# A change to a kernel

A Trainium2 kernel in raw Bass. Each change is traced through the code before it is run; then its result is given, and at the end why.

## The inputs

From the reference program:

~~~python
kernel_name = 'mk_early_fusion_embed_d1_tok_img768_r4_f2aedc'
~~~

The reference program's inputs, by name, type and shape:

~~~text
x: float32 [16, 3, 96, 96]
x_txt: int32 [16, 128]
L0_tok_gamma: float32 [3840]
L0_tok_beta: float32 [3840]
L0_tok_W: float32 [3840, 192]
L0_tok_b: float32 [192]
L0_txt_color_W: float32 [4, 64]
L0_txt_shape_W: float32 [4, 64]
L0_txt_quantity_W: float32 [4, 64]
L0_txt_special_W: float32 [6, 192]
L0_attn_Wqkv: float32 [192, 576]
L0_attn_bqkv: float32 [576]
L0_attn_Wb1: float32 [192, 128]
L0_attn_Wb2: float32 [128, 60]
L0_attn_temperature: float32 [1]
L0_attn_Wproj: float32 [192, 192]
L0_attn_bproj: float32 [192]
L0_attn_ln_w: float32 [192]
L0_attn_ln_b: float32 [192]
L0_attn_mn_w: float32 [16]
L0_attn_mn_b: float32 [16]
L0_ffn_v_w: float32 [192]
L0_ffn_v_b: float32 []
L0_ffn_gate_w: float32 [192, 8]
L0_ffn_gate_b: float32 [8]
L0_ffn_w1: float32 [8, 192, 768]
L0_ffn_b1: float32 [8, 768]
L0_ffn_w2: float32 [8, 768, 192]
L0_ffn_b2: float32 [8, 192]
L0_ffn_out_w: float32 [2, 192]
L0_ffn_out_b: float32 [192]
L0_ffn_bk_scale: float32 [192]
~~~

## The kernel

This version passes the check below. Parts that the changes do not touch are left out, as marked.

~~~python
import concourse.bass as bass
from concourse import mybir
from contextlib import ExitStack
B, CH, IMG, PATCH = 16, 3, 96, 16
SIDE = IMG // PATCH
NI = SIDE * SIDE
NT = 128
L = NI + NT
D = 192
DH = D // 2
NH, HD = 12, 16
HH = NH // 2
# ... lines 13 to 17 left out
SHIFTS = 5
PDIM = PATCH * PATCH * CH * SHIFTS
WIN = PATCH + 2
KP = 2 * CH * WIN
NK = WIN // 2
PAIRS = B // 2
SLOTS = 3 * PAIRS
PC = 2 * L
PT = 128 * PAIRS
TILES = NE + (2 * B * L - NE) // 128
SROWS = TILES * 128
ROW = D + 2
PLANE = B * L
# ... lines 31 to 36 left out
for _name, _n in (("pe", D), ("ident", 128), ("causal", 128), ("icausal", NI), ("before", 128), ("blk", HH * VE),
                  ("hmask", HH), ("mult", NK), ("iota8", NE), ("valid", SLOTS), ("trash", 2 * SLOTS),
# ... lines 39 to 44 left out
    def done(self, ins):
        ins.then_inc(self.sem, 1)
        self.k += 1
# ... lines 48 to 54 left out
    def sync(self):
        value = self.base + self.k
        self.eng.wait_ge(self.sem, value if self.i is None else self.i * self.per + value)
def early_fusion_block(nc, a, out):
    F, BF = mybir.dt.float32, mybir.dt.bfloat16
    I32, U32 = mybir.dt.int32, mybir.dt.uint32
    ALU, ACT, AX = mybir.AluOpType, mybir.ActivationFunctionType, mybir.AxisListType
    ds = bass.ds
    sorted_rows = nc.dram_tensor("sorted_rows", (SROWS + 2 * PAIRS * 128, ROW), F, kind="Internal").ap()
    planes = nc.dram_tensor("planes", (2 * PLANE + 128, D), F, kind="Internal").ap()
    v_dram = nc.dram_tensor("v_dram", (B, L), F, kind="Internal").ap()
    g_dram = nc.dram_tensor("g_dram", (B, L, 2), F, kind="Internal").ap()
    ctx = ExitStack()
    with ctx:
        def sb(name, shape, dt=F):
            return ctx.enter_context(nc.sbuf_tensor(name, shape, dt))
        cst = sb("cst", [128, NCONST])
        def C(name, p=128):
            return cst[0:p, CW[name][0]:CW[name][1]]
        arena1 = sb("arena1", [128, NE * 2 * FF])
        xwin = arena1[0:KP, 0:NK * PT].rearrange("p (k n) -> p k n", k=NK)
        w1 = arena1[0:DH + 1, :].rearrange("p (h n) -> p h n", h=2)
        plane_in = arena1[:, 0:2 * SLOTS * D].rearrange("p (k s n) -> p k s n", k=2, n=D)
        arena2 = sb("arena2", [128, 4 * B * L])
        wpatch = arena2[0:KP, 0:SHIFTS * NK * D].rearrange("p (k n) -> p k n", n=D)
        qk = arena2[0:DH, :].rearrange("p (c n) -> p c n", c=4)
        w2 = arena2[:, 0:NE * FC * D].rearrange("p (f n) -> p f n", f=FC)
        rows = sb("rows", [128, 2, SLOTS, ROW])
        u = rows[:, 0, :, 2:ROW]
# ... lines 84 to 89 stand in the diff
        vx = sb("vx", [128, SLOTS, NH, HD])
        vflat = vx[:, :, :, :].rearrange("p s h e -> p (s h e)")
        usq = vx[:, :, :, :].rearrange("p s h e -> p s (h e)")
        tok_i = vflat[0:70, 0:B * NT].bitcast(I32)
        used = {}
        def carve(phase, p, n, start=0):
            at = used.get(phase, start)
            used[phase] = at + n
            assert at + n <= NE * 2 * FF, (phase, at + n)
            return arena1[0:p, at:at + n]
        weff = carve("patch", KP, NK * (D + 1), NK * PT).rearrange("p (k n) -> p k n", k=NK)
        gb = carve("patch", KP, 2 * SHIFTS * NK)
        gsum = carve("patch", 128, D)
        tokb = carve("patch", 128, D)
        tb = carve("patch", 128, D)
        table = carve("patch", 70, D)
        istat = carve("patch", 128, 8 * PAIRS).rearrange("p (k g) -> p k g", k=8)
        xn = carve("attn", 128, 6 * D).rearrange("p (u s n) -> p u s n", u=2, s=3)
        xnT = carve("attn", DH, 4 * PC).rearrange("p (u h n) -> p u h n", u=2, h=2)
        ek = carve("attn", DH, 2 * PC).rearrange("p (u n) -> p u n", u=2)
        rk = carve("attn", DH, 2 * PC).rearrange("p (u n) -> p u n", u=2)
        th = carve("attn", 128, 2 * RANK).rearrange("p (u n) -> p u n", u=2)
        sg = carve("attn", 128, 2 * RANK).rearrange("p (u n) -> p u n", u=2)
        sgT = carve("attn", 128, 256).rearrange("p (u n) -> p u n", u=2)
        ximg = carve("attn", DH, 4 * 128).rearrange("p (u h n) -> p u h n", u=2, h=2)
        kimg = carve("attn", DH, 4 * 128).rearrange("p (u h n) -> p u h n", u=2, h=2)
        kst = carve("attn", DH, 4 * PC).rearrange("p (u h n) -> p u h n", u=2, h=2)
        qst = carve("attn", DH, 4 * PC).rearrange("p (u h n) -> p u h n", u=2, h=2)
# ... lines 118 to 125 left out
        ones = sb("ones", [128, 128])
        eps_t = sb("eps_t", [128, 1])
        st = sb("st", [128, SLOTS, 6])
        mv = sb("mv", [128, SLOTS, 2])
# ... lines 130 to 146 left out
        wp_raw = sb("wp_raw", [DH, 2, D])
        wp = sb("wp", [DH + 1, 2, D])
        mnwb = sb("mnwb", [DH, 2])
        bproj = sb("bproj", [128, D])
# ... lines 151 to 189 left out
        sidx = sb("sidx", [128, 2 * SLOTS], I32)
        ecmp = within(place_c, 0, 1, (TILES + 2) * NE).rearrange("p (t e) -> p t e", e=NE)
        eidf = sb("eidf", [1, TILES + 2])
        eid = sb("eid", [1, TILES + 2], I32)
        vtok = sb("vtok", [128, SLOTS])
        ga = within(place_c, 0, 32, 2 * GLEN).rearrange("p (t c) -> p t c", c=2)
        gs = within(place_c, 2 * GLEN, 32, 2 * GLEN).rearrange("p (t c) -> p t c", c=2)
        ge = within(place_c, 4 * GLEN, B, 2 * L).rearrange("p (t c) -> p t c", c=2)
        vv = within(place_c, 4 * GLEN + 2 * L, 32, L)
        gq = sb("gq", [32, 4])
        gg = within(place_b, 0, B, 4 * L).rearrange("p (k n) -> p k n", k=4)
        g2 = within(place_b, 4 * L, B, 2 * L).rearrange("p (n k) -> p n k", k=2)
        pool_turn = sb("pool_turn", [1, TILES])
        gtok = sb("gtok", [128, SLOTS, 2])
        bank = [ctx.enter_context(nc.psum_tensor(f"bank{n}", [128, 512], F)) for n in range(8)]
        pbank = [bank[0], bank[1], bank[2], bank[5]]
        class Sems(dict):
            def __missing__(self, name):
                self[name] = ctx.enter_context(nc.semaphore(name))
                return self[name]
        s = Sems()
        for n in ("constants_in", "dve_chain", "act_chain", "pool_chain"):
            s[n]
        ctx.enter_context(nc.allow_non_contiguous_dma(reason="one value of every token"))
        block = ctx.enter_context(nc.Block())
        TXT = [(0, NI), (1, L + NI)]
        def slot_cols(t, k):
            if k < 2:
# ... lines 218 to 230 stand in the diff
            sp.dma_start(w1, a["w1"]).then_inc(s["w1_in"], 16)
            sp.dma_start(w2, a["w2"]).then_inc(s["w2_in"], 16)
            sp.dma_start(b2b, a["b2"]).then_inc(s["b2_in"], 16)
            def by_token(dram):
                return dram
            sp.wait_ge(s["v_ready"], 1)
            vt = vtok[:, :].rearrange("p (i k) -> p k i", k=3)
            vd = v_dram.rearrange("(i b) l -> b l i", b=2)
            for b in range(2):
                sp.dma_start(vd[b, NI:L], vt[:, b]).then_inc(s["v_out"], 16)
                sp.dma_start(vd[b, 0:NI], vt[64 * b:64 * b + NI, 2]).then_inc(s["v_out"], 16)
            sp.wait_ge(s["v_out"], 64)
            sp.dma_start(vv[0:B, :], v_dram).then_inc(s["v_in"], 16)
            sp.dma_start(vv[B:2 * B, :], v_dram[:, ::-1]).then_inc(s["v_in"], 16)
            sp.wait_ge(s["list_written"], 16 * 2 * SLOTS)
            for t in range(2):
                sp.dma_start(xg[:, t, :], sorted_rows[128 * t:128 * (t + 1)]).then_inc(s[f"xg_in{t}"], 16)
            def load_tile(t, w):
                sp.wait_ge(s["xgT_taken"], t + 1)
                sp.dma_start(xg[:, w, :], sorted_rows[ds(128 * (t + 2), 128), :]).then_inc(s[f"xg_in{w}"], 16)
            with sp.Fori(0, GTILES // 4) as it:
                for j in range(4):
                    load_tile(it * 4 + j, j % 2)
            load_tile(GTILES, 0)
            sp.wait_ge(s["recurrence_done"], 1)
            sp.dma_start(ge[:, :, :], gs[B:2 * B, 0:L, :]).then_inc(s["ge_in"], 16)
            load_tile(GTILES + 1, 1)
            sp.wait_ge(s["green_ready"], 1)
            sp.dma_start(g_dram, g2[:, :, :]).then_inc(s["g_out"], 16)
            load_tile(GTILES + 2, 0)
            sp.wait_ge(s["g_out"], 16)
            gd = g_dram.rearrange("(i b) l c -> b l i c", b=2)
            gv = gtok[:, :, :].rearrange("p (i k) c -> p k i c", k=3)
            for b in range(2):
                sp.dma_start(gv[:, b], gd[b, NI:L]).then_inc(s["gtok_in"], 16)
                sp.dma_start(gv[64 * b:64 * b + NI, 2], gd[b, 0:NI]).then_inc(s["gtok_in"], 16)
            load_tile(GTILES + 3, 1)
            with sp.Fori(GTILES // 4 + 1, TILES // 4) as it:
                for j in range(4):
                    load_tile(it * 4 + j, j % 2)
            sp.wait_ge(s["l1_psum"], 2 + TILES + 1)
            for k in range(2):
                sp.wait_ge(s[f"plane_written{k}"], 8 * TILES)
            pd = planes[0:2 * PLANE].rearrange("(k i b l) n -> k b l i n", k=2, b=2, l=L)
            pv_ = plane_in.rearrange("p k (i j) n -> p k j i n", j=3)
            for k in range(2):
                for b in range(2):
                    sp.dma_start(pv_[:, k, b], pd[k, b, NI:L]).then_inc(s["planes_in"], 16)
                    sp.dma_start(pv_[64 * b:64 * b + NI, k, 2], pd[k, b, 0:NI]).then_inc(s["planes_in"], 16)
            sp.wait_ge(s["total_ready"], 1)
            od = out.rearrange("(i b) l n -> b l i n", b=2)
            hv = h[:, :, :].rearrange("p (i j) n -> p j i n", j=3)
            for b in range(2):
                sp.dma_start(od[b, NI:L], hv[:, b]).then_inc(s["out_written"], 16)
                sp.dma_start(od[b, 0:NI], hv[64 * b:64 * b + NI, 2]).then_inc(s["out_written"], 16)
            sp.wait_ge(s["out_written"], 64)
        @block.gpsimd
        def _(pool):
            nc.gpsimd.memset(ones[:, :], 1.0)
            nc.gpsimd.memset(eps_t[:, :], EPS).then_inc(s["filled"], 1)
# ... lines 291 to 302 left out
                for n in range(SLOTS):
                    pool.indirect_dma_start(out=sorted_rows,
                                            out_offset=bass.IndirectOffsetOnAxis(ap=sidx[:, k * SLOTS + n:k * SLOTS + n + 1].bitcast(U32), axis=0),
                                            in_=rows[:, k, n, :], in_offset=None).then_inc(s["list_written"], 16)
            pool.sem_inc(s["turn_taken"], 1)
            def write_tiles(it, first):
                for j in range(4):
                    t = it * 4 + j
                    pool.wait_ge(s["y2_ready"], 2 + t + 1)
                    if not (first and j == 0):
                        pool.wait_ge(s[f"plane_written{(j + 1) % 2}"], 32 * it + 16 * ((j + 1) // 2))
                    P.tensor_copy(pool_turn[:, ds(t, 1)], eps_t[0:1, :]).then_inc(s["turn_taken"], 1)
                    pool.indirect_dma_start(out=planes,
                                            out_offset=bass.IndirectOffsetOnAxis(ap=meta_i[:, j:j + 1].bitcast(U32), axis=0),
                                            in_=y2[:, j % 2, :], in_offset=None).then_inc(s[f"plane_written{j % 2}"], 16)
            write_tiles(0, True)
            with pool.Fori(1, TILES // 4) as it:
                write_tiles(it, False)
        @block.scalar
        def _(act):
            for dst, src in ((gb, "patch_gb"), (table, "table"), (tb, "tok_b"), (wraw[:, :, :], "wattn"),
                             (lnwb[:, :], "lnwb"), (bqk0[:, :], "bqk"), (bv0[:, :], "bv"), (wb2[:, :], "wb2"),
                             (wp_raw[:, :, :], "wproj"), (mnwb[:, :], "mnwb"), (bproj[:, :], "bproj"),
                             (temp[:, 0:1], "temp"), (gw[:, :, :], "gate_w"),
                             (spec[:, :, :], "spec")):
                act.dma_start(dst, a[src]).then_inc(s["small_in"], 16)
            act.wait_ge(s["windows_in"], 16)
# ... lines 330 to 341 stand in the diff
            A = nc.scalar
            act.sem_inc(s["xnT_taken"], 2)
            act.sem_inc(s["qk_taken"], 2)
            act.sem_inc(s["th_ready"], 2)
            act.sem_inc(s["sgT_taken"], 1)
            act.wait_ge(s["ln_ready"], 1)
            act.wait_ge(s["attn_weights_ready"], 1)
            with act.Fori(0, PAIRS // 2) as it:
                for par_i in range(2):
                    i, w = it * 2 + par_i, par_i
                    for k in range(3):
                        n, b = 3 * i + k, (w + k) % 2
                        act.wait_ge(s["xnT_psum"], 6 + n + 1)
                        if k == 0:
                            act.wait_ge(s["tok_psum"], 3 * i + 3)
                            act.wait_ge(s["qk_done"], 4 * i + 2)
                        src = bank[b][0:DH, 0:256].rearrange("p (h n) -> p h n", h=2)
                        if k < 2:
                            A.activation(xnT[:, w, :, k * L + NI:(k + 1) * L], src, ACT.Copy).then_inc(s["xnT_taken"], 1)
                        else:
                            A.activation(ximg[:, w], src, ACT.Copy)
                            for f in range(2):
                                last = A.activation(xnT[:, w, f, :].rearrange("p (b n) -> p b n", b=2)[:, :, 0:NI],
                                                    src[:, f, :].rearrange("p (b n) -> p b n", b=2)[:, :, 0:NI], ACT.Copy)
                            last.then_inc(s["xnT_taken"], 1)
                    for k in range(3):
                        n, b = 3 * i + k, (w + k) % 2
# ... lines 369 to 372 left out
                    def qk_take(c):
# ... lines 374 to 376 left out
                        A.activation(ek[:, c % 2, :], bank[2 + c % 2][0:DH, 0:PC], ACT.Exp, bias=bqk[:, c:c + 1])
                        A.activation(rk[:, c % 2, :], bank[2 + c % 2][0:DH, 0:PC], ACT.Relu,
                                     bias=bqk[:, c:c + 1]).then_inc(s["qk_taken"], 1)
# ... lines 380 to 429 left out
            A.activation(lnr[:, 2, :], lnr[:, 1, :], ACT.Sqrt, scale=1.0 / HD, bias=eps_t[:, :]).then_inc(s["hsd_ready"], 1)
            act.sem_inc(s["uhT_taken"], 2)
            act.sem_inc(s["x2T_taken"], 2)
            for psum, taken, used, dst in (("uhT_psum", "uhT_taken", "proj_psum", oT), ("x2T_psum", "x2T_taken", "logit_psum", x2T)):
                if dst is x2T:
                    act.wait_ge(s["means2_ready"], 1)
                    A.activation(ln[:, 0, :], mv[:, :, 1], ACT.Sqrt, bias=eps_t[:, :]).then_inc(s["sd2_ready"], 1)
# ... lines 437 to 443 left out
            A.activation(wk[:, 1, :], wk[:, 0, :], ACT.Exp).then_inc(s["ratio_ready"], 1)
            act.sem_inc(s["hid_ready"], 2)
            act.sem_inc(s["y2_ready"], 2)
            def gelu(t, w):
                for f in range(2):
                    act.wait_ge(s["l1_psum"], 2 + t + 1)
                    act.wait_ge(s["hT_psum"], t + 1)
                    ins = A.activation(hid[:, w, 384 * f:384 * (f + 1)], bank[1 + 2 * w + f][:, 0:384], ACT.Gelu_apprx_tanh)
                ins.then_inc(s["hid_ready"], 1)
            gelu(0, 0)
            with act.Fori(0, TILES // 4) as it:
                for j in range(4):
                    t = it * 4 + j
                    gelu(t + 1, (j + 1) % 2)
                    act.wait_ge(s["y1_ready"], 1 + t + 1)
                    act.wait_ge(s["turn_taken"], t + 1)
                    A.activation(y2[:, j % 2, :], y1[:, j % 2, :], ACT.Copy, scale=meta_w[:, j:j + 1]).then_inc(s["y2_ready"], 1)
        @block.tensor
        def _(pe):
            pe.wait_ge(s["constants_in"], 16)
            pe.wait_ge(s["small_in"], 16 * SMALL)
            pe.wait_ge(s["filled"], 1)
            for c in range(4):
                for f in range(2):
                    last = nc.tensor.matmul(bank[3][0:DH, 100 + c:101 + c], wraw[:, f, DH * c:DH * (c + 1)],
                                            lnwb[:, 2 + f:3 + f], start=f == 0, stop=f == 1)
            for f in range(2):
# ... lines 471 to 490 stand in the diff
            last.then_inc(s["gain_sums"], 1)
            pe.wait_ge(s["windows_in"], 16)
# ... lines 493 to 505 stand in the diff
            pe.sem_inc(s["sgT_psum"], 2)
            pe.sem_inc(s["par_psum"], 2)
            pe.wait_ge(s["attn_weights_ready"], 1)
            with pe.Fori(0, PAIRS // 2) as it:
                for par_i in range(2):
                    i, w = it * 2 + par_i, par_i
                    for k in range(3):
                        n, b = 3 * i + k, (w + k) % 2
                        pe.wait_ge(s["xn_ready"], n + 1)
                        pe.wait_ge(s["xnT_taken"], n + 1)
                        for f in range(2):
                            last = nc.tensor.transpose(bank[b][0:DH, 128 * f:128 * (f + 1)],
                                                       xn[:, w, k, DH * f:DH * (f + 1)], C("ident"))
                        last.then_inc(s["xnT_psum"], 1)
                    def token_product(k):
                        n, b = 3 * i + k, 4 + (w + k) % 2
                        pe.wait_ge(s["xnT_taken"], 2 + n + 1)
                        pe.wait_ge(s["tok_taken"], n + 1)
                        for f in range(2):
                            lhsT = xnT[:, w, f, k * L + NI:(k + 1) * L] if k < 2 else ximg[:, w, f, :]
                            last = nc.tensor.matmul(bank[b][:, 0:TW], lhsT, wtok[:, f, :], start=f == 0, stop=f == 1)
                        last.then_inc(s["tok_psum"], 1)
                    def qk_product(c):
                        m = 4 * i + c
                        pe.wait_ge(s["qk_taken"], m + 1)
                        for f in range(2):
                            last = nc.tensor.matmul(bank[2 + c % 2][0:DH, 0:PC], wqk[:, f, DH * c:DH * (c + 1)],
                                                    xnT[:, w, f, :], start=f == 0, stop=f == 1)
                        last.then_inc(s["qk_psum"], 1)
                    def hidden_transpose(k):
# ... lines 536 to 538 left out
                        nc.tensor.transpose(bank[6][:, 0:128], sg[:, (w + k) % 2, :], C("ident")).then_inc(s["sgT_psum"], 1)
# ... lines 540 to 562 left out
            with pe.Fori(0, PAIRS // 2) as it:
                for par_i in range(2):
# ... lines 565 to 567 left out
                    for f in range(2):
                        last = nc.tensor.transpose(bank[6][:, DH * f:DH * (f + 1)], kimg[:, w, f, :],
                                                   C("ident", DH)[:, 0:DH])
# ... lines 571 to 632 left out
            for src, ready, psum, taken, dst, used, done, wgt, cols in (
                    (uh, "uh_ready", "uhT_psum", "uhT_taken", oT, "proj_taken", "proj_psum", wp, D),
                    (x2, "x2_ready", "x2T_psum", "x2T_taken", x2T, "logit_taken", "logit_psum", gw, NE + 1)):
                with pe.Fori(0, PAIRS // 2) as it:
                    for w in range(2):
                        i = it * 2 + w
                        pe.wait_ge(s[ready], i + 1)
                        def rows_out(k):
                            n, b = 3 * i + k, (w + k) % 2
                            pe.wait_ge(s[taken], n + 1)
                            for f in range(2):
                                last = nc.tensor.transpose(bank[b][0:DH, 128 * f:128 * (f + 1)],
                                                           src[:, w, k, DH * f:DH * (f + 1)], C("ident"))
# ... lines 646 to 668 left out
            def token_transpose(t, w, count):
# ... lines 670 to 673 left out
                for f in range(2):
                    last = nc.tensor.transpose(bank[0][0:DH, 128 * f:128 * (f + 1)], xg[:, w, 2 + DH * f:2 + DH * (f + 1)],
                                               C("ident"))
# ... lines 677 to 693 left out
            with pe.Fori(0, TILES // 4) as it:
                for j in range(4):
# ... lines 696 to 699 left out
                    for f in range(2):
                        pe.wait_ge(s["hT_taken"], 2 * t + f + 1)
                        for q in range(3):
                            last = nc.tensor.transpose(bank[5 + f][:, 128 * q:128 * (q + 1)],
                                                       hid[:, w, 384 * f + 128 * q:384 * f + 128 * (q + 1)], C("ident"))
                        last.then_inc(s["hT_psum"] if f else s["hT_half"], 1)
                    token_transpose(t + 2, w, 2 * it + j // 2 + 2)
                    for c in range(FC):
                        if c % 3 == 0:
                            pe.wait_ge(s["hT_taken"], 2 + 2 * t + c // 3 + 1)
                        if c == 0:
                            pe.wait_ge(s["y1_ready"], t + 1)
                        last = nc.tensor.matmul(bank[7][:, 0:D], hT[:, w, 128 * c:128 * (c + 1)], w2[:, c, ds(e0 * D, D)],
                                                start=c == 0, stop=c == FC - 1)
                    last.then_inc(s["y_psum"], 1)
        @block.vector
        def _(dve):
            ch = Chain(dve, s["dve_chain"])
            V = nc.vector
            dve.wait_ge(s["constants_in"], 16)
            dve.wait_ge(s["tokens_in"], 16)
            ch.done(V.tensor_scalar(tokneg, tok_i, 0, 64.0, ALU.is_lt, ALU.mult))
            ch.sync()
            ch.done(V.tensor_tensor(tok_f, tokneg, tok_i, ALU.add))
            ch.sync()
            V.tensor_scalar(tok_f, tok_f, 69.0, C("tok", 70), ALU.min, ALU.is_equal).then_inc(s["onehot_ready"], 1)
            dve.wait_ge(s["small_in"], 16 * SMALL)
            for f in range(2):
                V.tensor_scalar(wqk[:, f, :], wraw[:, f, 0:4 * DH], lnwb[:, f:f + 1], None, ALU.mult)
                V.tensor_scalar(wtok[:, f, 0:D], wraw[:, f, 4 * DH:4 * DH + D], lnwb[:, f:f + 1], None, ALU.mult)
                V.tensor_copy(wtok[:, f, D:TW], wraw[:, f, 4 * DH + D:])
                V.tensor_scalar(wp[0:DH, f, :], wp_raw[:, f, :], mnwb[:, 0:1], None, ALU.mult)
            V.tensor_scalar(temp[:, 1:2], temp[:, 0:1], 0.1, 2.0, ALU.max, ALU.min)
# ... lines 733 to 797 stand in the diff
            ch.done(V.tensor_tensor(ln[:, 2, :], mv[:, :, 1], ln[:, 1, :], ALU.mult))
            ch.sync()
            V.tensor_tensor(ln[:, 2, :], ln[:, 2, :], ln[:, 1, :], ALU.mult).then_inc(s["varx_ready"], 1)
            dve.wait_ge(s["sd_ready"], 2)
            ch.done(V.reciprocal(ln[:, 4, :], ln[:, 3, :]))
            ch.sync()
            V.tensor_scalar(ln[:, 5, :], ln[:, 3, :], 0.5, None, ALU.mult)
            V.tensor_tensor(ln[:, 4, :], ln[:, 4, :], ln[:, 1, :], ALU.mult).then_inc(s["ln_ready"], 1)
            dve.sem_inc(s["qk_done"], 6)
            dve.sem_inc(s["tok_taken"], 2)
            dve.sem_inc(s["par_taken"], 1)
            dve.wait_ge(s["ln_ready"], 1)
            dve.wait_ge(s["attn_weights_ready"], 1)
            with dve.Fori(0, PAIRS // 2) as it:
                for par_i in range(2):
                    i, w = it * 2 + par_i, par_i
                    dve.wait_ge(s["xnT_psum"], 3 * i + 3)
                    for k in range(3):
                        n = 3 * i + k
                        V.tensor_scalar(xn[:, w, k, :], h[:, ds(n, 1), :].rearrange("p a n -> p (a n)"), mv[:, ds(n, 1), 0],
                                        ln[:, 4, ds(n, 1)], ALU.subtract, ALU.mult).then_inc(s["xn_ready"], 1)
                    for k in range(3):
                        n, b = 3 * i + k, (w + k) % 2
                        dve.wait_ge(s["tok_psum"], 6 + n + 1)
                        dve.wait_ge(s["th_ready"], 2 + n + 1)
                        V.tensor_tensor(vx[:, ds(n, 1), :, :].rearrange("p a h e -> p (a h) e"),
                                        bank[4 + b][:, 0:D].rearrange("p (h e) -> p h e", h=NH),
# ... lines 825 to 847 left out
            V.tensor_tensor(gt[:, 1, :], gt[:, 1, :], gt[:, 3, :], ALU.subtract).then_inc(s["phase_ready"], 1)
# ... lines 849 to 866 left out
            def expand(i, f):
                for k in range(HH):
                    last = V.tensor_scalar(qbd[:, f, k, :], qk[:, f, ds(i * PC, PC)], C("hmask", DH)[:, k:k + 1],
                                           None, ALU.mult)
                last.then_inc(s["qbd_ready"], 1)
            def gate_values(i, w):
                dve.wait_ge(s["out_psum"], i + 1)
                V.tensor_tensor(vst[:, w, :, :, 0:HD].rearrange("p s h e -> p (s h) e"),
                                vx[:, ds(3 * i, 3), :, :].rearrange("p s h e -> p (s h) e"),
                                gt[:, 4, ds(3 * NH * i, 3 * NH)].unsqueeze(2).to_broadcast([128, 3 * NH, HD]),
# ... lines 877 to 879 left out
            def centre(i):
                dve.wait_ge(s["out_taken"], 1 + i + 1)
                for k in range(3):
                    last = V.tensor_reduce(lnr[:, 0, ds(3 * NH * i + NH * k, NH)], rows_of(i)[k], AX.X, ALU.add)
                last.then_inc(s["head_sums"], 1)
                dve.wait_ge(s["head_sums"], i + 1)
                for k in range(3):
                    last = V.scalar_tensor_tensor(rows_of(i)[k], lnr[:, 0, ds(3 * NH * i + NH * k, NH)].unsqueeze(2).to_broadcast([128, NH, HD]),
                                                  -1.0 / HD, rows_of(i)[k], ALU.mult, ALU.add)
                last.then_inc(s["uc_ready"], 1)
            def attention_masks(i, w, first=False, final=False):
                ch.k = 0
                ch.at(i)
                def mask(t):
# ... lines 894 to 896 left out
                    V.tensor_tensor(sm[:, tri, :].rearrange("p (h n) -> p h n", h=3),
                                    bank[tri][:, 0:384].rearrange("p (h n) -> p h n", h=3),
                                    C("causal").unsqueeze(1).to_broadcast([128, 3, 128]), ALU.mult).then_inc(s["scores_taken"], 1)
# ... lines 900 to 902 left out
                for b in range(2):
                    last = V.tensor_tensor(sbd[:, b], bank[7 - b][0:DH, 0:2 * HH * VE].rearrange("p (c n) -> p c n", c=2),
                                           C("blk", DH).unsqueeze(1).to_broadcast([DH, 2, HH * VE]), ALU.mult)
# ... lines 906 to 913 left out
                V.tensor_tensor(si[:, 0:NH * NI].rearrange("p (h n) -> p h n", h=NH),
                                bank[2][:, 0:NH * NI].rearrange("p (h n) -> p h n", h=NH),
                                C("icausal").unsqueeze(1).to_broadcast([128, NH, NI]), ALU.mult).then_inc(s["si_taken"], 1)
# ... lines 917 to 928 left out
                ch.done(V.reciprocal(rden[:, :, :], rden[:, :, :]))
                ch.sync()
                for k in range(3):
                    last = V.tensor_tensor(rows_of(i)[k], o[k][:, :, 0:HD],
                                           rden[:, k, :].unsqueeze(2).to_broadcast([128, NH, HD]), ALU.mult)
# ... lines 934 to 946 left out
            V.tensor_reduce(lnr[:, 1, :], usq.rearrange("p s (h e) -> p (s h) e", h=NH), AX.X, ALU.add).then_inc(s["hvar_ready"], 1)
# ... lines 948 to 952 left out
            ch.done(V.reciprocal(lnr[:, 2, :], lnr[:, 2, :]))
# ... lines 954 to 956 left out
            def head_norm(i, w):
                dve.wait_ge(s["uhT_psum"], 3 * i + 3)
                uv = u[:, ds(3 * i, 3), :]
                for k in range(3):
                    last = V.tensor_tensor(uh[:, w, k].rearrange("p (h e) -> p h e", h=NH),
                                           u[:, ds(3 * i + k, 1), :].rearrange("p a (h e) -> p (a h) e", h=NH),
                                           lnr[:, 2, ds(3 * NH * i + NH * k, NH)].unsqueeze(2).to_broadcast([128, NH, HD]), ALU.mult)
                last.then_inc(s["uh_ready"], 1)
            def residual(i):
# ... lines 966 to 970 left out
                for k in range(3):
                    last = V.bn_stats(st[:, ds(3 * i + k, 1), :].rearrange("p a n -> p (a n)"), h[:, ds(3 * i + k, 1), :].rearrange("p a n -> p (a n)"))
# ... lines 973 to 987 left out
            for n in range(SLOTS):
                last = V.bn_aggr(mv[:, n, :], st[:, n, :])
            last.then_inc(s["means2_ready"], 1)
            dve.wait_ge(s["sd2_ready"], 1)
            ch.done(V.reciprocal(ln[:, 1, :], ln[:, 0, :]))
            ch.sync()
            def token_norm(i, w):
                dve.wait_ge(s["x2T_psum"], 3 * i + 3)
                dve.wait_ge(s["x2_copied"], i + 1)
                for k in range(3):
                    last = V.tensor_scalar(x2[:, w, k], h[:, ds(3 * i + k, 1), :].rearrange("p a n -> p (a n)"), mv[:, ds(3 * i + k, 1), 0],
                                           ln[:, 1, ds(3 * i + k, 1)], ALU.subtract, ALU.mult)
# ... lines 1000 to 1024 left out
            V.tensor_tensor(wk[:, 0, :], m8[:, :, 1], m8[:, :, 0], ALU.subtract).then_inc(s["gap_ready"], 1)
            for k in range(2):
                ch.done(V.tensor_copy(ixf[:, k, :], ix[:, :, k]))
            V.tensor_copy(beforeb[:, :], C("before"))
            ch.done(V.memset(onesb[:, :], 1.0))
            ch.sync()
            ch.done(V.tensor_tensor(ohf[:, :, :], ixf[:, :, :].rearrange("p k s -> p (k s)").unsqueeze(2).to_broadcast([128, 2 * SLOTS, NE]),
                                    C("iota8").unsqueeze(1).to_broadcast([128, 2 * SLOTS, NE]), ALU.is_equal))
            ch.sync()
            for k in range(2):
                last = V.tensor_tensor(ohb[:, k * SLOTS:(k + 1) * SLOTS, :], ohf[:, k * SLOTS:(k + 1) * SLOTS, :],
                                       C("valid").unsqueeze(2).to_broadcast([128, SLOTS, NE]), ALU.mult)
# ... lines 1037 to 1040 left out
            ch.done(V.reciprocal(wk[:, 0, :], wk[:, 0, :]))
# ... lines 1042 to 1045 left out
            V.tensor_copy(rows[:, :, :, 1], C("place").rearrange("p (k s) -> p k s", k=2))
# ... lines 1047 to 1049 left out
            for e in range(NE):
                ch.done(V.tensor_tensor_scan(inc[:, e, :], ones[:, 0:2 * SLOTS], tot[:, e, :], 0.0, ALU.mult, ALU.add))
            ch.sync()
            ch.done(V.tensor_tensor(ohf[:, :, :].rearrange("p s e -> p (s e)").rearrange("p (e s) -> p e s", e=NE),
                                    inc[:, :, 2 * SLOTS - 1:2 * SLOTS].to_broadcast([128, NE, 2 * SLOTS]),
                                    C("steps").unsqueeze(1).to_broadcast([128, NE, 2 * SLOTS]), ALU.is_gt))
            ch.sync()
            ch.done(V.tensor_reduce(cnt[:, 0, :], ohf[:, :, :].rearrange("p s e -> p (s e)").rearrange("p (e s) -> p e s", e=NE), AX.X, ALU.add))
            ch.sync()
            ch.done(V.tensor_tensor_scan(cnt[:, 1, :], ones[:, 0:NE], cnt[:, 0, :], 0.0, ALU.mult, ALU.add))
            ch.sync()
            ch.done(V.tensor_tensor(cnt[:, 2, :], cnt[:, 1, :], cnt[:, 0, :], ALU.subtract))
            ch.done(V.tensor_tensor(inc[:, :, :], inc[:, :, :], tot[:, :, :], ALU.subtract))
            ch.done(V.tensor_tensor(ecmp[:, :, :], cnt[0:1, 1, :].unsqueeze(1).to_broadcast([1, TILES + 2, NE]),
                                    C("tile8", 1).rearrange("p (t e) -> p t e", e=NE), ALU.is_le))
            ch.sync()
            ch.done(V.tensor_scalar(cnt[:, 3, :], cnt[:, 2, :], 128.0, None, ALU.mult))
            ch.done(V.tensor_reduce(eidf[:, :], ecmp[:, :, :], AX.X, ALU.add))
            ch.sync()
            V.tensor_scalar(eid[:, :], eidf[:, :], NE - 1.0, None, ALU.min).then_inc(s["eid_ready"], 1)
            ch.done(V.tensor_tensor(inc[:, :, :], inc[:, :, :], cnt[:, 3, :].unsqueeze(2).to_broadcast([128, NE, 2 * SLOTS]), ALU.add))
# ... lines 1071 to 1076 left out
            ch.done(V.tensor_reduce(pos[:, :], ohf[:, :, :], AX.X, ALU.add))
            ch.sync()
            V.tensor_tensor(sidx[:, :], pos[:, :], C("trash"), ALU.add).then_inc(s["places_ready"], 1)
# ... lines 1080 to 1087 left out
            ch.done(V.scalar_tensor_tensor(ga[:, 0:L, 0], vv[:, :], -2.0, C("sign", 32)[:, 0:L], ALU.add, ALU.mult))
# ... lines 1089 to 1091 left out
            def recurrence(first, steps):
                for g in range(steps):
# ... lines 1094 to 1097 left out
                    ch.done(V.reciprocal(gq[:, 1:2], gq[:, 0:1]))
# ... lines 1099 to 1107 left out
            def green():
                dve.wait_ge(s["recurrence_done"], 1)
                dve.wait_ge(s["ge_in"], 16)
                ch.done(V.tensor_tensor(gg[:, 1, :], ge[:, :, 0], C("sign", B)[:, 0:L], ALU.mult))
                ch.sync()
                ch.done(V.tensor_tensor(gg[:, 0, :], gg[:, 0, :], gg[:, 1, ::-1], ALU.add))
                ch.done(V.tensor_tensor(gg[:, 2, :], gs[0:B, 0:L, 1], ge[:, ::-1, 1], ALU.add))
                ch.sync()
                ch.done(V.scalar_tensor_tensor(gg[:, 0, :], vv[0:B, :], -2.0, gg[:, 0, :], ALU.add, ALU.subtract))
# ... lines 1117 to 1123 left out
                ch.done(V.reciprocal(gg[:, 1, :], gg[:, 1, :]))
# ... lines 1125 to 1174 left out
            V.tensor_tensor(gg[:, 0, :], gs[0:B, 0:L, 0], C("sign", B)[:, 0:L], ALU.mult).then_inc(s["recurrence_done"], 1)
# ... lines 1176 to 1199 left out
def laid_out(inp):
# ... lines 1201 to 1207 left out
    win = win.reshape(B, CH, SIDE, SIDE, WIN, NK, 2).transpose(6, 1, 4, 5, 0, 2, 3).reshape(KP, NK, B, NI)
    arr["xwin"] = np.pad(win, ((0, 0), (0, 0), (0, 0), (0, 64 - NI))).reshape(KP, NK, PT)
    def windowed(t):
        n = t.shape[1]
        t = t.reshape(PATCH, PATCH, SHIFTS, CH, n)
        o = np.zeros((2, CH, WIN, SHIFTS, NK, n), t.dtype)
        for sft, (dr, dc) in enumerate(((1, 1), (1, 0), (1, 2), (0, 1), (2, 1))):
# ... lines 1215 to 1218 left out
        return o.reshape(KP, SHIFTS * NK, n)
    arr["wpatch"] = windowed(f["L0_tok_W"])
    arr["patch_gb"] = np.concatenate([windowed(f[k][:, None])[..., 0] for k in ("L0_tok_gamma", "L0_tok_beta")], 1)
    arr["tokens"] = f["x_txt"].reshape(B * NT)
# ... lines 1223 to 1235 left out
    arr["mnwb"] = np.stack([np.tile(f["L0_attn_mn_w"], HH), np.tile(f["L0_attn_mn_b"], HH)], 1)
    arr["bproj"] = rep(f["L0_attn_bproj"])
# ... lines 1238 to 1249 left out
    pos = np.arange(NT, dtype=np.float32)[:, None]
    inv = np.exp(-(np.arange(0, D, 2, dtype=np.float32) / np.float32(D)) * np.float32(np.log(10000.0))).astype(np.float32)
    ang = pos * inv
    c["pe"] = np.stack([np.sin(ang), np.cos(ang)], -1).reshape(NT, D)
# ... lines 1254 to 1259 left out
    ones = np.ones((PDIM, 1), np.float32)
    mult = windowed(ones)[..., 0].reshape(KP, SHIFTS, NK).sum(1)
    c["mult"] = np.concatenate([mult, np.zeros((128 - KP, NK))], 0)
# ... lines 1263 to 1280 left out
def kernel(**inputs):
# ... lines 1282 to 1289 left out
    out = nc.dram_tensor("out_0_dram", (B, L, D), _mybir.dt.float32, kind="ExternalOutput").ap()
# ... lines 1291 to 1293 left out
~~~

## The check

Each version is built for the chip and then run in the instruction-level simulator with its race detector on. The run must end, and the outputs must be finite and agree with the reference within bounds. A version can fail by a data race, a semaphore race, a deadlock, NaN or inf, wrong values, a read of memory that it has not written, or a refusal by the build. The simulator fills memory that was never written with NaN and refuses most reads of bytes that still belong to an earlier tile.

## Change 1, to the kernel above

~~~diff
--- before.py
+++ after.py
@@ -84,6 +84,7 @@
         p0 = rows[:, :, :, :].rearrange("p k s n -> p (k s n)")
         XS = NK * 128
         xsq = p0[0:KP, 0:2 * XS].rearrange("p (u k n) -> p u k n", u=2, k=NK)
+        xss = p0[0:KP, 2 * XS + 2 * B * NT:2 * XS + 2 * B * NT + PT]
         tok_f = p0[0:70, 2 * XS:2 * XS + B * NT]
         tokneg = p0[0:70, 2 * XS + B * NT:2 * XS + 2 * B * NT]
         h = sb("h", [128, SLOTS, D])
@@ -218,13 +219,18 @@
                 return t[:, k * L + NI:(k + 1) * L]
             return t.rearrange("p (b n) -> p b n", b=2)[:, :, 0:64]
         SMALL = 14
+        GROUPS = ((0, PAIRS - 2), (PAIRS - 2, PAIRS))
         @block.sync
         def _(sp):
             sp.dma_start(cst[:, :], a["consts"]).then_inc(s["constants_in"], 16)
             sp.dma_start(tok_i, a["tokens"].partition_broadcast(70)).then_inc(s["tokens_in"], 16)
-            sp.dma_start(wpatch, a["wpatch"]).then_inc(s["patch_weights_in"], 16)
+            sp.wait_ge(s["small_in"], 16 * SMALL)
+            for q in range(SHIFTS):
+                sp.dma_start(wpatch[:, NK * q:NK * (q + 1), :],
+                             a["wpatch"][:, NK * q:NK * (q + 1), :]).then_inc(s[f"patch_weights_in{q}"], 16)
             sp.dma_start(xwin, a["xwin"]).then_inc(s["windows_in"], 16)
             sp.wait_ge(s["constants_in"], 16)
+            sp.wait_ge(s["windows_in"], 16)
             sp.dma_start(sorted_rows[0:SROWS + 256].rearrange("(t p) n -> p t n", p=128),
                          C("fill").unsqueeze(1).to_broadcast([128, TILES + 2, ROW])).then_inc(s["list_filled"], 16)
             sp.wait_ge(s["out_taken"], 1 + PAIRS)
@@ -330,12 +336,13 @@
             act.wait_ge(s["onehot_ready"], 1)
             for g in range(PAIRS):
                 if g >= 2:
-                    act.wait_ge(s["patch_sums"], g - 1)
+                    act.wait_ge(s["squares_folded"], g - 1)
                 nc.scalar.activation(xsq[:, g % 2], xwin[:, :, 128 * g:128 * (g + 1)], ACT.Square).then_inc(s["squares_ready"], 1)
             act.wait_ge(s["filled"], 1)
-            act.wait_ge(s["ivar_ready"], 1)
-            nc.scalar.activation(istat[:, 4, :], istat[:, 3, :], ACT.Sqrt, bias=eps_t[:, :]).then_inc(s["isd_ready"], 1)
-            act.wait_ge(s["stats_ready"], 1)
+            for n, (g0, g1) in enumerate(GROUPS):
+                act.wait_ge(s["ivar_ready"], n + 1)
+                nc.scalar.activation(istat[:, 4, g0:g1], istat[:, 3, g0:g1], ACT.Sqrt, bias=eps_t[:, :]).then_inc(s["isd_ready"], 1)
+            act.wait_ge(s["stats_ready"], len(GROUPS))
             nc.scalar.activation(ln[:, 0, :], mv[:, :, 1], ACT.Sqrt, bias=eps_t[:, :]).then_inc(s["sd_ready"], 1)
             act.wait_ge(s["varx_ready"], 1)
             nc.scalar.activation(ln[:, 3, :], ln[:, 2, :], ACT.Sqrt, bias=eps_t[:, :]).then_inc(s["sd_ready"], 1)
@@ -471,20 +478,22 @@
                 last = nc.tensor.matmul(bank[7][:, D:2 * D], lnwb[:, 2 + f:3 + f].to_broadcast([DH, 128]),
                                         wraw[:, f, 4 * DH:4 * DH + D], start=f == 0, stop=f == 1)
             for f in range(2):
-                last = nc.tensor.matmul(bank[6][:, D:2 * D], mnwb[:, 1:2].to_broadcast([DH, 128]), wp_raw[:, f, :],
+                last = nc.tensor.matmul(bank[7][:, 0:D], mnwb[:, 1:2].to_broadcast([DH, 128]), wp_raw[:, f, :],
                                         start=f == 0, stop=f == 1)
             last.then_inc(s["attn_bias_sums"], 1)
+            for c in range(SHIFTS * NK):
+                if c % NK == 0:
+                    pe.wait_ge(s[f"patch_weights_in{c // NK}"], 16)
+                last = nc.tensor.matmul(bank[6][:, 0:D], gb[:, SHIFTS * NK + c:SHIFTS * NK + c + 1].to_broadcast([KP, 128]),
+                                        wpatch[:, c, :], start=c == 0, stop=c == SHIFTS * NK - 1)
+                if c % NK == NK - 1:
+                    last.then_inc(s["beta_sums"], 1)
             pe.wait_ge(s["onehot_ready"], 1)
             for b in range(B):
                 if b >= 2:
                     pe.wait_ge(s["text_taken"], b - 1)
                 nc.tensor.matmul(bank[4 + b % 2][:, 0:D], tok_f[:, NT * b:NT * (b + 1)], table, start=True,
                                  stop=True).then_inc(s["text_psum"], 1)
-            pe.wait_ge(s["patch_weights_in"], 16)
-            for c in range(SHIFTS * NK):
-                last = nc.tensor.matmul(bank[6][:, 0:D], gb[:, SHIFTS * NK + c:SHIFTS * NK + c + 1].to_broadcast([KP, 128]),
-                                        wpatch[:, c, :], start=c == 0, stop=c == SHIFTS * NK - 1)
-            last.then_inc(s["beta_sums"], 1)
             pe.wait_ge(s["weff_ready"], 1)
             for k in range(NK):
                 last = nc.tensor.matmul(bank[7][:, 0:D], ones[0:KP, :], weff[:, k, 0:D], start=k == 0, stop=k == NK - 1)
@@ -493,13 +502,14 @@
             for g in range(PAIRS):
                 if g == PAIRS - 2:
                     pe.wait_ge(s["text_taken"], B)
+                    pe.wait_ge(s["squares_folded"], PAIRS)
+                    for m in range(PAIRS):
+                        last = nc.tensor.matmul(bank[3][:, m:m + 1], xss[:, 128 * m:128 * (m + 1)], ones[0:KP, 0:1],
+                                                start=True, stop=True)
+                    last.then_inc(s["square_sums"], 1)
                 for k in range(NK):
-                    nc.tensor.matmul(pbank[g // 2][:, (D + 1) * (g % 2):(D + 1) * (g % 2 + 1)],
-                                     xwin[:, k, 128 * g:128 * (g + 1)], weff[:, k, :], start=k == 0, stop=k == NK - 1)
-                pe.wait_ge(s["squares_ready"], g + 1)
-                for k in range(NK):
-                    last = nc.tensor.matmul(bank[3][:, g:g + 1], xsq[:, g % 2, k, :], weff[:, k, D:D + 1],
-                                            start=k == 0, stop=k == NK - 1)
+                    last = nc.tensor.matmul(pbank[g // 2][:, (D + 1) * (g % 2):(D + 1) * (g % 2 + 1)],
+                                            xwin[:, k, 128 * g:128 * (g + 1)], weff[:, k, :], start=k == 0, stop=k == NK - 1)
                 last.then_inc(s["patch_sums"], 1)
             pe.sem_inc(s["xnT_psum"], 6)
             pe.sem_inc(s["tok_psum"], 6)
@@ -733,65 +743,69 @@
             dve.wait_ge(s["attn_bias_sums"], 1)
             V.tensor_tensor(bqk[:, :], bank[3][0:DH, 100:104], bqk0[:, :], ALU.add)
             V.tensor_tensor(bv[:, :], bank[7][:, D:2 * D], bv0[:, :], ALU.add)
-            V.tensor_tensor(wp[DH:DH + 1, 1, :], bank[6][DH:DH + 1, D:2 * D], bproj[DH:DH + 1, :],
+            V.tensor_tensor(wp[DH:DH + 1, 1, :], bank[7][DH:DH + 1, 0:D], bproj[DH:DH + 1, :],
                             ALU.add).then_inc(s["attn_weights_ready"], 1)
+            wq = [wpatch[:, NK * q:NK * (q + 1), :] for q in range(SHIFTS)]
+            V.tensor_copy(weff[:, :, D], C("mult", KP))
+            for q in range(SHIFTS):
+                dve.wait_ge(s["beta_sums"], q + 1)
+                ch.done(V.tensor_tensor(wq[q], wq[q], gb[:, NK * q:NK * (q + 1)].unsqueeze(2).to_broadcast([KP, NK, D]), ALU.mult))
+                if q >= 2:
+                    ch.sync()
+                    ch.done(V.tensor_tensor(wq[q - 1], wq[q - 1], wq[q - 2], ALU.add))
+            ch.sync()
+            V.tensor_tensor(weff[:, :, 0:D], wq[SHIFTS - 2], wq[SHIFTS - 1], ALU.add).then_inc(s["weff_ready"], 1)
+            ch.done(V.tensor_tensor(tokb, bank[6][:, 0:D], tb, ALU.add))
             text = [3 * (b // 2) + b % 2 for b in range(B)]
             for b in range(B):
                 dve.wait_ge(s["text_psum"], b + 1)
                 V.scalar_tensor_tensor(h[:, text[b], :], bank[4 + b % 2][:, 0:D], float(D) ** 0.5, C("pe"),
                                        ALU.mult, ALU.add).then_inc(s["text_taken"], 1)
+            for g in range(PAIRS):
+                dve.wait_ge(s["squares_ready"], g + 1)
+                ch.done(V.tensor_tensor(xsq[:, g % 2], xsq[:, g % 2], C("mult", KP).unsqueeze(2).to_broadcast([KP, NK, 128]), ALU.mult))
+                ch.sync()
+                V.tensor_reduce(xss[:, 128 * g:128 * (g + 1)], xsq[:, g % 2].rearrange("p k n -> p n k"), AX.X,
+                                ALU.add).then_inc(s["squares_folded"], 1)
             dve.wait_ge(s["text_taken"], B)
             for b in range(B):
                 ch.done(V.bn_stats(st[:, text[b], :], h[:, text[b], :]))
             ch.sync()
             for b in range(B):
                 V.bn_aggr(mv[:, text[b], :], st[:, text[b], :])
-            dve.wait_ge(s["beta_sums"], 1)
-            NW = SHIFTS * NK
-            for q in range(SHIFTS):
-                ch.done(V.tensor_tensor(wpatch[:, NK * q:NK * (q + 1), :], wpatch[:, NK * q:NK * (q + 1), :],
-                                        gb[:, NK * q:NK * (q + 1)].unsqueeze(2).to_broadcast([KP, NK, D]), ALU.mult))
-            ch.done(V.tensor_tensor(tokb, bank[6][:, 0:D], tb, ALU.add))
-            ch.sync()
-            wq = [wpatch[:, NK * q:NK * (q + 1), :] for q in range(SHIFTS)]
-            ch.done(V.tensor_tensor(wq[0], wq[0], wq[1], ALU.add))
-            ch.done(V.tensor_tensor(wq[2], wq[2], wq[3], ALU.add))
-            ch.sync()
-            ch.done(V.tensor_tensor(wq[0], wq[0], wq[2], ALU.add))
-            V.tensor_copy(weff[:, :, D], C("mult", KP))
-            ch.sync()
-            V.tensor_tensor(weff[:, :, 0:D], wq[0], wq[4], ALU.add).then_inc(s["weff_ready"], 1)
             dve.wait_ge(s["gain_sums"], 1)
             ch.done(V.tensor_copy(gsum, bank[7][:, 0:D]))
-            dve.wait_ge(s["patch_sums"], PAIRS)
-            for g in range(PAIRS):
-                V.tensor_scalar(istat[:, 0, g:g + 1], pbank[g // 2][:, (D + 1) * (g % 2) + D:(D + 1) * (g % 2 + 1)],
-                                1.0 / PDIM, None, ALU.mult)
-                ch.done(V.tensor_scalar(istat[:, 1, g:g + 1], bank[3][:, g:g + 1], 1.0 / PDIM, None, ALU.mult))
-            ch.sync()
-            ch.done(V.tensor_tensor(istat[:, 2, :], istat[:, 0, :], istat[:, 0, :], ALU.mult))
-            ch.sync()
-            ch.done(V.tensor_tensor(istat[:, 3, :], istat[:, 1, :], istat[:, 2, :], ALU.subtract))
-            ch.sync()
-            V.tensor_scalar(istat[:, 3, :], istat[:, 3, :], 0.0, None, ALU.max).then_inc(s["ivar_ready"], 1)
-            ch.done(V.tensor_scalar(istat[:, 6, :], istat[:, 0, :], -1.0, None, ALU.mult))
-            dve.wait_ge(s["isd_ready"], 1)
-            ch.done(V.reciprocal(istat[:, 5, :], istat[:, 4, :]))
-            ch.sync()
             img = lambda g: h[:, 3 * g + 2, :]
-            for g in range(PAIRS):
-                ch.done(V.scalar_tensor_tensor(img(g), gsum, istat[:, 6, g:g + 1],
-                                               pbank[g // 2][:, (D + 1) * (g % 2):(D + 1) * (g % 2) + D], ALU.mult, ALU.add))
-            ch.sync()
-            for g in range(PAIRS):
-                ch.done(V.scalar_tensor_tensor(img(g), img(g), istat[:, 5, g:g + 1], tokb, ALU.mult, ALU.add))
-            ch.sync()
-            for g in range(PAIRS):
-                ch.done(V.bn_stats(st[:, 3 * g + 2, :], img(g)))
-            ch.sync()
-            for g in range(PAIRS):
-                last = V.bn_aggr(mv[:, 3 * g + 2, :], st[:, 3 * g + 2, :])
-            last.then_inc(s["stats_ready"], 1)
+            dve.wait_ge(s["square_sums"], 1)
+            ch.done(V.tensor_scalar(istat[:, 1, :], bank[3][:, 0:PAIRS], 1.0 / PDIM, None, ALU.mult))
+            for n, (g0, g1) in enumerate(GROUPS):
+                dve.wait_ge(s["patch_sums"], g1)
+                for g in range(g0, g1):
+                    ch.done(V.tensor_scalar(istat[:, 0, g:g + 1], pbank[g // 2][:, (D + 1) * (g % 2) + D:(D + 1) * (g % 2 + 1)],
+                                            1.0 / PDIM, None, ALU.mult))
+                ch.sync()
+                ch.done(V.tensor_tensor(istat[:, 2, g0:g1], istat[:, 0, g0:g1], istat[:, 0, g0:g1], ALU.mult))
+                ch.sync()
+                ch.done(V.tensor_tensor(istat[:, 3, g0:g1], istat[:, 1, g0:g1], istat[:, 2, g0:g1], ALU.subtract))
+                ch.sync()
+                V.tensor_scalar(istat[:, 3, g0:g1], istat[:, 3, g0:g1], 0.0, None, ALU.max).then_inc(s["ivar_ready"], 1)
+                ch.done(V.tensor_scalar(istat[:, 6, g0:g1], istat[:, 0, g0:g1], -1.0, None, ALU.mult))
+                ch.sync()
+                for g in range(g0, g1):
+                    ch.done(V.scalar_tensor_tensor(img(g), gsum, istat[:, 6, g:g + 1],
+                                                   pbank[g // 2][:, (D + 1) * (g % 2):(D + 1) * (g % 2) + D], ALU.mult, ALU.add))
+                dve.wait_ge(s["isd_ready"], n + 1)
+                ch.done(V.reciprocal(istat[:, 5, g0:g1], istat[:, 4, g0:g1]))
+                ch.sync()
+                for g in range(g0, g1):
+                    ch.done(V.scalar_tensor_tensor(img(g), img(g), istat[:, 5, g:g + 1], tokb, ALU.mult, ALU.add))
+                ch.sync()
+                for g in range(g0, g1):
+                    ch.done(V.bn_stats(st[:, 3 * g + 2, :], img(g)))
+                ch.sync()
+                for g in range(g0, g1):
+                    last = V.bn_aggr(mv[:, 3 * g + 2, :], st[:, 3 * g + 2, :])
+                last.then_inc(s["stats_ready"], 1)
             dve.wait_ge(s["sd_ready"], 1)
             ch.done(V.reciprocal(ln[:, 1, :], ln[:, 0, :]))
             ch.sync()
~~~

### Trace

1. Diff hunks in order.
- Views: `xss` is added in `rows`.
- SP: waits for `small_in`; `wpatch` arrives in five chunks on `patch_weights_in0..4`; `windows_in` is awaited before the fill DMA; `GROUPS` = (0,6),(6,8).
- ACT: squares are throttled by `squares_folded`; `Sqrt` runs once per group; `stats_ready` is awaited at 2.
- PE, first part: the mnw bias sum moves from bank 6 to bank 7 columns 0:D; beta sums precede the text and increment five times.
- PE, patch loop: the 72 `xsq` products become 8 products of `xss` with `ones` in bank 3, at g==6.
- DVE: weight folding goes first, then text, square folding and statistics in two groups.

2. Sizes. KP = 2·3·18 = 108, NK = 9, PAIRS = 8, SLOTS = 24, PT = 1024, ROW = 194. `rows` holds 2·24·194 = 9312 floats per partition. XS = 1152, so `xsq` is 0:2304, `tok_f` 2304:4352, `tokneg` 4352:6400 and `xss` 6400:7424. There is no overlap and no overrun. No allocation is added. Five `wpatch` chunks of 9 cover all 45 rows, 8640 floats, inside `arena2` (10496).

3. Could SP's wait on `small_in` close a cycle? The increments are ACT's 14 DMAs, issued before any ACT wait; 16·14 is reached. ACT then waits for `windows_in`, which SP issues after `small_in`. The chain is one way. The added `windows_in` wait on SP follows SP's own issue of that DMA.

4. Bank 7, columns 0:D. PE finishes the D:2D group, then opens the 0:D group. Its `start` clears the bank's bits but not its data, and the D:2D group is already complete. `attn_bias_sums` sits on the last matmul. DVE reads bank 7 D:2D and row DH of 0:D, in the operation that increments `attn_weights_ready`. The input `bank[7][DH:DH+1, 0:D]`, `bproj` and the output all start at partition 96. Meanwhile PE writes bank 6, a different bank. PE's next bank 7 write is the gain sum after `weff_ready`, which is on a later DVE instruction; VectorE's queue is strict FIFO and that instruction follows `ch.sync()` waits. No collision follows.

5. Beta and weight folding. For c = 8, 17, 26, 35, 44 PE increments `beta_sums`, to 5 in all. DVE waits q+1 before scaling chunk q in place, so PE has finished reading that chunk.
- q=0,1: multiply only.
- q=2: `ch.sync()`, then wq1 += wq0.
- q=3: sync covers that add; wq2 += wq1.
- q=4: wq3 += wq2.
- Then sync, `weff` = wq3 + wq4.
All five scaled chunks are counted once. Does q=2 touch a chunk PE still reads? It touches 0, 1 and 2, and count 3 covers them. PE waits 16 on each chunk's own semaphore, so no partial DMA count leaks. `gb` is covered on both engines by `small_in`. The mult column copy precedes the `weff_ready` increment in the FIFO, with several waited instructions between. `tokb` reads bank 6 after count 5, when the accumulation is finished.

6. Text. PE issues b = 0, 1 into banks 4 and 5, then needs `text_taken` 1 for b=2. DVE reaches the text after folding, which depends on beta sums that PE already issued before the text. For b=15 PE needs 14. The order closes without a cycle. PE then waits for `weff_ready`, already passed by DVE before its first text operation.

7. Squares. ACT writes g=0,1 freely. g=2 waits `squares_folded` 1, which is fold 0 done with buffer 0; g=5 waits 4, fold 3 done with buffer 1; g=7 waits 6, fold 5 done. DVE waits `squares_ready` g+1, scales in place, syncs and reduces over k into 128 columns. `C("mult", KP)` is [108,9], unsqueezed and broadcast to [108,9,128]; `"p k n -> p n k"` with `AX.X` sums k. DVE needs ACT's g only; ACT needs DVE's g-2. Neither blocks.

8. The removed PE wait on `squares_ready` protected the `xsq` reads, which are gone. Is `xss` ready for PE? `pe.wait_ge(s["squares_folded"], PAIRS)` means 8 folds are complete, and DVE's folds need nothing from PE beyond the text. `xss[:, 128*m:...]` as [108,128] by `ones[0:KP, 0:1]` gives [128,1]; both operands are SBUF and both span partitions 0:108. `ones` is covered by `filled`. The value Σp Σk mult·x² equals the old sum. Eight single-matmul groups each clear bits only, so earlier columns keep their data.

9. PSUM in the patch loop. g=0..5 use banks 0, 1, 2; g=6,7 use bank 5 after `text_taken` 16. Each half is a complete group before the next starts. DVE reads bank 3 after `square_sums`, while PE is in bank 5. For group 0 it waits `patch_sums` 6 and reads banks 0 to 2 while PE writes bank 5. Group 1 waits 8 before reading bank 5. Does DVE read `pbank` too early anywhere? Both the mean column and the `img` operation sit after that wait. `patch_sums` now sits on the product's last matmul, and matmuls complete in program order.

10. Gain sum. DVE waits `gain_sums`, copies `gsum`, and the group's first `ch.sync()` covers it. PE does not wait for that copy before patches, but those avoid bank 7.

11. Group statistics. `istat` row 1 is fully written first and covered by sync. Rows 0, 2, 3 each have a sync between writer and reader. ACT on group 0 reads row 3 columns 0:6; DVE's group 1 writes columns 6:8, disjoint. `istat` 6 is synced before its use as scalar, `isd_ready` n+1 guards the reciprocal, and a sync follows it, also covering `img` and `tokb`. `stats_ready` reaches 2, as ACT awaits. ACT waits `ivar_ready` 1 then 2, both produced before DVE's matching `isd_ready` wait. Text `mv` columns are written earlier in the same FIFO.

12. Reuse afterwards. `xn` overlaps `xwin`. DVE has waited `patch_sums` 8 and `squares_ready` 8 before writing it, so PE's and ACT's reads have ended. `xss` is last read before `square_sums`, which DVE awaited; later writes of `rows` follow that. The Chain's body is in left-out lines; nothing printed depends on them.

13. Weighing. Nothing printed fails. The riskiest new access is PE's read of `xss`, closed by the `squares_folded` wait at 8; next is the in-place scaling of `wpatch`, closed by `beta_sums` q+1. The forecast is that the version passes.

Verdict before the run: it passes the check (chance of passing: 90 in 100).

### Result

The version passed the check.

## Why change 1 passed

A near version failed with a data race:

~~~text
PsumBankConflict: PSUM bank conflict (core 0): DVE READ(bank6) and the earlier PE WRITE(bank6) both use PSUM bank 6, partitions 96-127, and nothing orders them: the earlier instruction is PE instruction #21 and engine DVE is only synchronized with PE instructions through #12.
Prior Instruction I-1104 :  PE Matmult out=[dt.float32@bank6_set:[[512, 128], [1, 192]]] in=[dt.float32@arena2_set+1536:[[10496, 108], [1, 192]], dt.float32@arena1_set+11006:[[12288, 108], [0, 128]]] start_tensor_calc=False stop_tensor_calc=False tile_size=(128, 128) tile_position=(0, 0)  update:S[beta_sums]++1
[cut]
~~~

From that version to this one:

~~~diff
--- before.py
+++ after.py
@@ -479,5 +479,5 @@
                                         wraw[:, f, 4 * DH:4 * DH + D], start=f == 0, stop=f == 1)
             for f in range(2):
-                last = nc.tensor.matmul(bank[6][:, D:2 * D], mnwb[:, 1:2].to_broadcast([DH, 128]), wp_raw[:, f, :],
+                last = nc.tensor.matmul(bank[7][:, 0:D], mnwb[:, 1:2].to_broadcast([DH, 128]), wp_raw[:, f, :],
                                         start=f == 0, stop=f == 1)
             last.then_inc(s["attn_bias_sums"], 1)
@@ -744,5 +744,5 @@
             V.tensor_tensor(bqk[:, :], bank[3][0:DH, 100:104], bqk0[:, :], ALU.add)
             V.tensor_tensor(bv[:, :], bank[7][:, D:2 * D], bv0[:, :], ALU.add)
-            V.tensor_tensor(wp[DH:DH + 1, 1, :], bank[6][DH:DH + 1, D:2 * D], bproj[DH:DH + 1, :],
+            V.tensor_tensor(wp[DH:DH + 1, 1, :], bank[7][DH:DH + 1, 0:D], bproj[DH:DH + 1, :],
                             ALU.add).then_inc(s["attn_weights_ready"], 1)
             wq = [wpatch[:, NK * q:NK * (q + 1), :] for q in range(SHIFTS)]
~~~

The fragile place is the bias sum from `mnwb`, because the beta sums now follow it on PE with no wait for DVE: `pe.wait_ge(s[f"patch_weights_in{c // NK}"], 16)` waits only for a DMA. They write `bank[6][:, 0:D]`. DVE, released by `attn_bias_sums`, may still be reading the bias row for `wp`.

The near version kept that row in `bank[6][DH:DH + 1, D:2 * D]`. Its message fits exactly. PE issues 8 + 2 + 2 = 12 matmuls up to `attn_bias_sums`, which matches "synchronized with PE instructions through #12". Nine more reach #21, the c = 8 product: its `wpatch` offset 1536 is 8·192, and it updates `beta_sums`. The DVE instruction is not printed, but partitions 96-127 contain row DH = 96, and the `wp` read is the only bank 6 read that DVE makes after `attn_bias_sums` and before its first wait on `beta_sums`; the `tokb` read follows count 5. So the `wp` read is the partner. The columns are disjoint, yet the bank is shared. The skill's PSUM page states the rule: guard by bank × quadrant, not by address. The message applies it too.

Here the row sits in `bank[7][DH:DH + 1, 0:D]`. PE next writes bank 7 for the gain sum, after `pe.wait_ge(s["weff_ready"], 1)`. DVE raises that only after the `wp` operation and the waited folding chain. The message says nothing of other banks. The version itself was run in the simulator only; on a chip it is not run.

The trace in hindsight. The forecast was right. Step 4 decided it: it placed the bias read in bank 7, PE's concurrent writes in bank 6, and the next bank 7 write behind `weff_ready`. Step 13 named `xss` as the riskiest access instead, although the near run broke at the bias bank.

Step 8 is false in "DVE's folds need nothing from PE beyond the text": in DVE's order they also follow the waits on `attn_bias_sums` and on `beta_sums` 1 to 5. PE issues all of these earlier, so no cycle arises. Step 12 is false in "nothing printed depends on them" for the Chain: every `ch.sync()` does. `done` and `sync` are printed; only part of the class is left out, and steps 4, 5, 7, 10 and 11 rest on it. The pass settles that doubt for this simulated run.

To carry over. When matmuls are moved ahead of a wait on VectorE, list every PSUM bank they write and every VectorE read of those banks still unfinished at that point; disjoint columns of one bank × quadrant give no protection.
